# A change to a kernel

A Trainium2 kernel in raw Bass. Each change is traced through the code before it is run; then its result is given, and at the end why.

## The inputs

The reference program's inputs, by name, type and shape:

~~~text
x: float32 [32, 128, 128]
ctx_1024: float32 [32, 77, 128]
mask_Bx1xSxS2_ff1: float32 [32, 1, 128, 77]
L0_attn_Wq: float32 [128, 128]
L0_attn_Wk: float32 [128, 128]
L0_attn_Wv: float32 [128, 128]
L0_attn_Wo: float32 [128, 128]
L0_attn_gn_weight: float32 [128]
L0_attn_gn_bias: float32 [128]
L0_xattn_wq_w: float32 [128, 128]
L0_xattn_wq_b: float32 [128]
L0_xattn_wk_w: float32 [128, 128]
L0_xattn_wk_b: float32 [128]
L0_xattn_wv_w: float32 [128, 128]
L0_xattn_wv_b: float32 [128]
L0_xattn_wo_w: float32 [128, 128]
L0_xattn_wo_b: float32 [128]
L0_ffn_ln1_g: float32 [128]
L0_ffn_ln1_b: float32 [128]
L0_ffn_attn_w: float32 [128, 128]
L0_ffn_ln2_g: float32 [128]
L0_ffn_ln2_b: float32 [128]
L0_ffn_gate_w: float32 [8, 128]
L0_ffn_gate_proj: float32 [8, 512, 128]
L0_ffn_up_proj: float32 [8, 512, 128]
L0_ffn_down_proj: float32 [8, 128, 512]
L1_attn_W_write: float32 [128, 128]
L1_attn_W_read: float32 [128, 128]
L1_attn_decay: float32 []
L1_attn_log_alpha: float32 []
L1_xattn_Wq: float32 [128, 128]
L1_xattn_Wk: float32 [128, 128]
L1_xattn_Wv: float32 [128, 128]
L1_xattn_Wp: float32 [128, 128]
L1_xattn_bp: float32 [128]
L1_xattn_lq1: float32 [4]
L1_xattn_lk1: float32 [4]
L1_xattn_lq2: float32 [4]
L1_xattn_lk2: float32 [4]
L1_xattn_subln_w: float32 [8]
L1_ffn_Wg: float32 [8, 128]
L1_ffn_W1: float32 [8, 256, 128]
L1_ffn_W2: float32 [8, 128, 256]
L1_ffn_W3: float32 [8, 256, 128]
~~~

## The kernel

This version passes the check below. Parts that the changes do not touch are left out, as marked.

~~~python
import math
from collections import namedtuple
from contextlib import ExitStack
import concourse.bass as bass
import numpy as np
from concourse import mybir
F32 = mybir.dt.float32
F16 = mybir.dt.float16
BF16 = mybir.dt.bfloat16
I32 = mybir.dt.int32
ALU = mybir.AluOpType
ACT = mybir.ActivationFunctionType
# ... lines 13 to 15 left out
def build(nc, D, out):
    NB, S, C = D["x_tok"].shape[1], D["x_T"].shape[2], D["x_T"].shape[0]
    SK = D["ctx_T"].shape[2]
    GB = 4
    NG = NB // GB
    GN = GB * S
# ... lines 22 to 25 left out
    with ExitStack() as ctx:
# ... lines 27 to 31 left out
        x_tok = sb("x_tok_sb", [P, NB, C])
        x_Tp = sb("x_T_sb", [P, NB * S + 8])
        x_T = x_Tp[:, 8:].rearrange("p (b t) -> p b t", b=NB)
# ... lines 35 to 66 left out
        rows_d = nc.dram_tensor("choice_rows", (NB * S, C), F32, kind="Internal").ap()
        sums_d = nc.dram_tensor("choice_sums", (NB * S, C), F32, kind="Internal").ap()
# ... lines 69 to 74 left out
        def group(G):
            return slice(G * GB, (G + 1) * GB)
        def bank4(bank):
            return ps[:, bank, :].rearrange("p (b c) -> p b c", b=GB)
        def tokens_of(table, G):
            return table[G * GN:(G + 1) * GN, :].rearrange("(b t) c -> t b c", b=GB)
# ... lines 81 to 87 left out
        class Link:
            def __init__(self, e, done, before=0):
                self.e, self.done, self.n = e, done, before
            def __call__(self, ins):
                ins.then_inc(self.done, 1)
                self.n += 1
                self.e.wait_ge(self.done, self.n)
        L = signals("load", "proj x_T0 x_T1 picks cols mats decay x_tok later moe0 mask moe1")
# ... lines 96 to 99 left out
        normed = signal("x_normalized")
        LN_AT = {"ret": 0, "x0": NG, "moe": 2 * NG, "fin": 4 * NG, "mem": 5 * NG, "x1": 6 * NG, "choice": 7 * NG}
        NORMED = {"ret": 0, "x0": NG, "fin": 2 * NG, "mem": 3 * NG, "x1": 4 * NG, "choice": 5 * NG}
        xT_full, xT_free = signal("x_T_turned"), signal("x_T_renewed")
        RENEWED = {"ret": 0, "fin": NG, "mem": 2 * NG}
# ... lines 105 to 115 left out
        def layer_rstd(e, at, G):
            e.wait_ge(N.aggr, at + 1)
            e.tensor_scalar(veps[:, group(G)], mv[:, group(G), 1], EPS, None, ALU.add).then_inc(N.eps, 1)
            e.wait_ge(N.eps, at + 1)
            e.tensor_tensor(rstd[:, group(G)], veps[:, group(G)], minus_half[:, 0:GB], ALU.pow).then_inc(N.rstd, 1)
# ... lines 121 to 126 left out
        def x_tile(G):
            return lambda i: x_tok[:, G * GB + i, :]
        def turn(e, bank, src):
            for i in range(GB):
                ins = e.transpose(ps[:, bank, i * S:(i + 1) * S], src(i), ident)
            return ins
        def add_to_x(e, G, summand, times=1.0):
            return e.scalar_tensor_tensor(x_tok[:, group(G), :], x_tok[:, group(G), :], times, summand,
# ... lines 135 to 137 left out
        def loads_sync(e):
            e.dma_start(proj[:, :, :], D["proj"]).then_inc(L.proj, 16)
            e.dma_start(x_T[:, 0:16, :], D["x_T"][:, 0:16, :]).then_inc(L.x_T0, 16)
            e.dma_start(x_T[:, 16:32, :], D["x_T"][:, 16:32, :]).then_inc(L.x_T1, 16)
# ... lines 142 to 145 left out
            e.dma_start(x_tok[:, :, :], D["x_tok"]).then_inc(L.x_tok, 16)
# ... lines 147 to 174 left out
        def ret_tensor(e):
            def project(G, which):
# ... lines 177 to 180 left out
                if which == 0:
                    e.wait_ge(L.x_T0 if G < NG // 2 else L.x_T1, 16)
                    ins = e.matmul(ps[:, bank, :], W("ret_q"), x_T[:, group(G), :], start=True, stop=True)
                elif which == 1:
                    ins = e.matmul(ps[:, bank, :], W("ret_k"), x_T[:, group(G), :], start=True, stop=True)
                else:
                    for i in range(GB):
                        ins = e.matmul(ps[:, bank, i * S:(i + 1) * S], x_T[:, G * GB + i, :], W("ret_v"),
# ... lines 189 to 201 left out
            def values(b):
                G, i = divmod(b, GB)
                e.wait_ge(R.masked, 2 * b + 2)
                e.wait_ge(R.free7, 3 * G + 3)
                if G >= 2:
                    e.wait_ge(R.y_copied, G - 1)
                for j in range(2):
                    for g in range(4):
                        ins = e.matmul(ps[32 * g:32 * g + 32, 4 + G % 2, i * S:(i + 1) * S], vB[:, G % 2, i, g, j, :],
                                       aT[:, b % 2, g, j, :], start=j == 0, stop=j == 1)
                ins.then_inc(R.av, 1)
# ... lines 213 to 217 left out
            for b in range(NB + 1):
# ... lines 219 to 221 left out
                if b >= 1:
                    values(b - 1)
# ... lines 224 to 230 left out
            for G in range(NG + 2):
# ... lines 232 to 239 left out
                if G >= 2:
                    g = G - 2
                    e.wait_ge(normed, NORMED["ret"] + g + 1)
                    if g >= 2:
                        e.wait_ge(xT_free, RENEWED["ret"] + g - 1)
                    turn(e, 4 + g % 2, x_tile(g)).then_inc(xT_full, 1)
        def ret_vector(e):
# ... lines 247 to 282 left out
            e.wait_ge(L.x_tok, 16)
            for G in range(NG + 1):
                if G < NG:
                    e.wait_ge(R.out, G + 1)
                    add_to_x(e, G, bank4(G % 3)).then_inc(R.added, 1)
                    e.wait_ge(R.added, G + 1)
                    layer_stats(e, LN_AT["ret"] + G, G, x_tile(G))
                if G >= 1:
                    normalize(e, LN_AT["ret"] + G - 1, G - 1, x_tile(G - 1), x_tile(G - 1)).then_inc(normed, 1)
        def ret_scalar(e):
            def project(G, which):
# ... lines 294 to 299 left out
                if which == 0:
                    for j in range(2):
                        ins = e.activation(qB[:, s, j, :], ps[:, bank, :], ACT.Copy, scale=picks[:, j:j + 1])
                elif which == 1:
                    ins = e.copy(kT[:, s, :], ps[:, bank, :])
                else:
                    for i in range(GB):
# ... lines 307 to 309 left out
                        ins = e.copy(dst, ps[:, bank, i * C:(i + 1) * C].rearrange("p (g j d) -> p g j d", g=4, j=2))
                ins.then_inc(R.free7, 1)
            def affine(G):
                for b in range(G * GB, (G + 1) * GB):
                    ins = e.activation(yT[:, b, :], yT[:, b, :], ACT.Identity, scale=y_scale[:, b:b + 1],
# ... lines 315 to 321 left out
            for b in range(NB + 1):
                G, i = divmod(b, GB)
                if i == 0 and G >= 1:
                    e.wait_ge(R.av, b)
                    e.copy(yT[:, group(G - 1), :], bank4(4 + (G - 1) % 2)).then_inc(R.y_copied, 1)
# ... lines 327 to 332 left out
            for G in range(NG + 2):
                if G + 1 < NG:
                    affine(G + 1)
                if G >= 2:
                    g = G - 2
                    e.wait_ge(xT_full, RENEWED["ret"] + g + 1)
                    e.copy(x_T[:, group(g), :], bank4(4 + g % 2)).then_inc(xT_free, 1)
# ... lines 340 to 343 left out
        def ret_left(e):
            e.wait_ge(xT_free, RENEWED["ret"] + NG)
# ... lines 346 to 371 left out
        def jobs7(b):
            G, i = divmod(b, GB)
            jobs = ((("q", G + 1), ("k", G + 1)), (("V0", G + 1), ("V1", G + 1)), (("out", G - 1), ("V2", G + 1)),
                    (("renew", G - 2), None))[i]
            made = ("q", "k", "V0", "V1", "V2")
            return [job if job and (0 < job[1] < NG if job[0] in made else 0 <= job[1] < NG) else None for job in jobs]
        USE7 = {(what, 0): n for n, what in enumerate(("q", "k", "V0", "V1", "V2"))}
# ... lines 379 to 383 left out
        def x0_tensor(e):
            def job7(what, G):
# ... lines 386 to 388 left out
                if what == "q":
                    ins = e.matmul(ps[:, 7, :], W("x0_q"), x_T[:, group(G), :], start=True, stop=True)
                elif what == "k":
                    ins = e.matmul(ps[:, 7, 0:GB * SK], W("x0_k"), ctx_T[:, group(G), :], start=True, stop=True)
                elif what in ("V0", "V1", "V2"):
                    if what == "V0":
# ... lines 395 to 398 left out
                elif what == "out":
# ... lines 400 to 403 left out
                else:
                    e.wait_ge(normed, NORMED["x0"] + G + 1)
                    ins = turn(e, 7, x_tile(G))
# ... lines 407 to 428 left out
            def values(b):
                G, i = divmod(b, GB)
                e.wait_ge(X.exped, 2 * b + 2)
                if i == 0:
                    e.wait_ge(X.free7, USE7["V2", G] + 1)
                if b >= 2 and b % 2 == 0:
                    e.wait_ge(X.val_free, b // 2)
                for summing in range(2):
                    at = (2 * (b % 2) + summing) * S
                    for T in range(3):
                        for g in range(4):
                            ch = slice(32 * g, 32 * g + 32)
                            ins = e.matmul(ps[ch, 6, at:at + S],
                                           xmask[:, 4 if T else 3, ch] if summing else c_V[:, G % 2, T, i, ch],
                                           c_pT[:, b % 2, g, T, :], start=T == 0, stop=T == 2)
                ins.then_inc(X.val_full, 1)
# ... lines 445 to 450 left out
            for what in ("V0", "V1", "V2"):
                job7(what, 0)
            for b in range(X_LAST):
# ... lines 454 to 461 left out
                if 0 <= b - 1 < NB:
                    values(b - 1)
# ... lines 464 to 467 left out
        def x0_vector(e):
# ... lines 469 to 498 left out
            def add_up(G):
# ... lines 500 to 502 left out
                add_to_x(e, G, bank4(7)).then_inc(X.free7, 1)
                e.wait_ge(X.free7, n)
                layer_stats(e, LN_AT["x0"] + G, G, x_tile(G))
# ... lines 506 to 530 left out
        def x0_scalar(e):
            def job7(what, G):
# ... lines 533 to 536 left out
                if what == "q":
# ... lines 538 to 541 left out
                    ins = e.activation(c_qT[:, s, :], ps[:, 7, :], ACT.Identity, scale=Q_FACTOR, bias=qbias[:, 0:1])
                elif what == "k":
                    if G >= 2:
                        e.wait_ge(X.scored, 2 * GB * (G - 1))
                    for j in range(4):
                        ins = e.activation(c_kB[:, s, j, :, :], ps[:, 7, 0:GB * SK].rearrange("p (b k) -> p b k", b=GB),
                                           ACT.Identity, scale=picks[:, 2 + j:3 + j], bias=kbias[:, j:j + 1])
                elif what in ("V0", "V1", "V2"):
# ... lines 550 to 553 left out
                    for j in range(4):
# ... lines 555 to 557 left out
                        ins = e.copy(dst[:, :, :, j, :], src[:, :, :, j, :])
                else:
                    ins = e.copy(x_T[:, group(G), :], bank4(7))
                ins.then_inc(X.free7, 1)
            def exponentials(u):
# ... lines 563 to 566 left out
                e.activation(c_pT[:, b % 2, 2 * half:2 * half + 2, :, :].rearrange("p g t q -> p g (t q)"),
                             ps[:, 4:6, 0:3 * S], ACT.Exp, scale=-NEG).then_inc(X.exped, 1)
# ... lines 569 to 576 left out
            def normalized(G):
                e.wait_ge(X.shift, 2 * G + 2)
                for i in range(GB):
                    b = G * GB + i
                    ins = e.activation(x_tok[:, b, :], x_tok[:, b, :], ACT.Identity, scale=rstd[:, b:b + 1],
                                       bias=c_shift[:, b:b + 1])
                ins.then_inc(normed, 1)
            for what in ("q", "k", "V0", "V1", "V2"):
# ... lines 585 to 600 left out
        def x0_gpsimd(e):
# ... lines 602 to 612 left out
            def norm_shift(G):
                at = LN_AT["x0"] + G
                layer_rstd(e, at, G)
                e.tensor_scalar(c_shift[:, group(G)], mv[:, group(G), 0], -1.0, None, ALU.mult).then_inc(X.shift, 1)
                e.wait_ge(N.rstd, at + 1)
                e.wait_ge(X.shift, 2 * G + 1)
                e.tensor_tensor(c_shift[:, group(G)], c_shift[:, group(G)], rstd[:, group(G)],
# ... lines 620 to 624 left out
            for b in range(X_LAST):
# ... lines 626 to 628 left out
                if i == 1 and G < NG:
                    e.tensor_tensor(x_tok[:, group(G), :], x_tok[:, group(G), :],
# ... lines 631 to 635 left out
        def x0_sync(e):
            e.dma_start(c_mask[:, 0:GB, :], D["mask"][:, 0:GB, :]).then_inc(L.mask, 16)
            for G in range(2):
                e.dma_start(c_rep[:, G, :, :, :], D["ctx_win"][:, group(G), :, :]).then_inc(x0_in[G], 16)
            e.wait_ge(L.mask, 16)
            e.dma_start(c_mask[:, GB:, :], D["mask"][:, GB:, :]).then_inc(L.mask, 16)
            for G in range(NG - 2):
                e.wait_ge(X.full7, USE7["V2", G] + 1)
                e.dma_start(c_rep[:, G % 2, :, :, :], D["ctx_win"][:, group(G + 2), :, :]).then_inc(x0_in[G % 2], 16)
        def x0_left(e):
            e.wait_ge(X.free7, len(USE7))
        A_NAMES = ("nat_full nat_free split tr_full exped val_full sums_in val_free full2 free2 full3 free3 mT_full mT_free "
                   "keys z squares rms cN biased init lam rows_out sums_out")
        A, AB = second_life("x1", A_NAMES, R, R_END)
# ... lines 650 to 671 left out
        a_e2 = sb("x1_e2", [P, GN], scope=a1_scope)
        a_rr = sb("x1_rr", [P, GN], scope=a1_scope)
        a_cN = sb("x1_cN", [P, GN], scope=a1_scope)
        a1_scope.close()
# ... lines 676 to 682 stand in the diff
            first = table[:, 256 * att:256 * att + 256].rearrange("p (t j k) -> p j t k", t=2, j=4)
            return first, table[:, 512 + 52 * att:564 + 52 * att].rearrange("p (j k) -> p j k", j=4)
# ... lines 685 to 692 stand in the diff
            uses = {2: {("V0", 0): 0, ("V4", 0): 1, ("q", 0): 2}, 3: {("k", 0): 0, ("V1", 0): 1}}
            before = {}
            for w in range(-1, A_LAST):
                before[w] = len(uses[2]), len(uses[3])
                for bank, job in zip((2, 3), misc_of(w)):
                    if job:
                        uses[bank][job] = len(uses[bank])
# ... lines 700 to 705 left out
        def emptied(what, g):
            return A.free2 if (what, g) in USE2 else A.free3
        def fills(what, g):
# ... lines 709 to 715 stand in the diff
                if 0 <= w < NB:
                    e.wait_ge(A.exped, AB.exped + 4 * w + 3)
                if what == "q":
                    ins = e.matmul(ps[:, bank, :], W("x1_q"), x_T[:, group(g), :], start=True, stop=True)
                elif what == "k":
                    ins = e.matmul(ps[:, bank, 0:GB * SK], W("x1_k"), ctx_T[:, group(g), :], start=True, stop=True)
                elif what in ("V0", "V1"):
                    k0 = P * (what == "V1")
                    e.wait_ge(ctx_in[g % 2], 16 * (g // 2 + 1))
                    for i in range(GB):
                        ins = e.matmul(ps[:, bank, i * C:(i + 1) * C], ctx_r[:, g % 2, i, k0:k0 + P], W("x1_v"),
                                       start=True, stop=True)
                elif what == "V4":
                    for i in range(GB):
                        ins = e.matmul(ps[0:104, bank, i * C:(i + 1) * C], ctx_r[:, g % 2, i, 256:360], W("x1_v"),
                                       start=True, stop=True)
                elif what == "rms":
                    e.wait_ge(A.squares, AB.squares + 2 * g + 2)
                    ins = e.matmul(ps[:, bank, :], mean8, a_sq[:, :], start=True, stop=True)
                elif what == "out":
                    e.wait_ge(A.cN, AB.cN + g + 1)
                    for i in range(GB):
                        ins = e.matmul(ps[:, bank, i * C:(i + 1) * C], a_cN[:, i * S:(i + 1) * S], W("x1_o"),
                                       start=True, stop=True)
                else:
                    e.wait_ge(normed, NORMED["x1"] + g + 1)
                    ins = turn(e, bank, x_tile(g))
                ins.then_inc(filled(what, g), 1)
            def by_query(b, s, n, part):
                g, att = 2 * (1 - s % 2) + n, s // 2
                G, i = divmod(b, GB)
                u = 8 * b + 2 * s + n
                first, rest = heads_of(a_kB[32 * g:32 * g + 32, G % 2, i, :], att)
                q_g = a_qT[32 * g:32 * g + 32, G % 2, i * S:(i + 1) * S]
                to = ps[:, QUERY_BANKS[u % 3], 0:4 * SK].rearrange("p (j k) -> p j k", j=4)
                if part == 0:
                    if u >= 3:
                        e.wait_ge(A.nat_free, AB.nat_free + u - 2)
                    e.matmul(to[:, :, 0:64].rearrange("p j (t k) -> p j t k", t=2), q_g, first, start=True, stop=True)
                else:
                    e.matmul(to[:, :, 64:SK], q_g, rest, start=True, stop=True).then_inc(A.nat_full, 1)
# ... lines 757 to 781 left out
            def slot(w, s):
                asked, keyed = w + 1 < NB, 0 <= w < NB
                if asked:
                    by_query(w + 1, s, 0, 0)
# ... lines 786 to 792 stand in the diff
                    by_key(w, s, 1, False)
                    by_key(w, s, 1, True)
                if asked:
                    by_query(w + 1, s, 1, 1)
# ... lines 797 to 799 left out
            def values(b, att, summing):
                G, i = divmod(b, GB)
                if att == 0 and summing == 0:
                    e.wait_ge(A.exped, AB.exped + 4 * b + 4)
                    for what in ("V0", "V1", "V4"):
                        e.wait_ge(emptied(what, G), empties(what, G) + 1)
                    if b:
                        e.wait_ge(A.val_free, AB.val_free + b)
                terms = ((2 * att, 0, 0), (2 * att + 1, 1, 0), (4, 2 + att, 1 + att))
                dest = slice((2 * att + summing) * S, (2 * att + summing + 1) * S)
                for T, v, m in terms:
                    rows_T = slice(0, T_ROWS[T])
                    for g in range(4):
                        ch = slice(32 * g, 32 * g + 32)
                        ins = e.matmul(ps[ch, 6, dest],
                                       xmask[rows_T, m, ch] if summing else a_V[rows_T, G % 2, v, i, ch],
                                       a_pT[rows_T, b % 2, g, T, :], start=T == 2 * att, stop=T == 4)
                if att == 1 and summing == 1:
                    ins.then_inc(A.val_full, 1)
            def turn_peaks(b):
                if b:
                    e.wait_ge(A.exped, AB.exped + 4 * b)
                e.wait_ge(A.split, AB.split + 4 * b + 4)
                for g in range(4):
                    ins = e.matmul(ps[32 * g:32 * g + 32, 4, 0:S], a_part[:, b % 2, g, :], ident16[:, :],
# ... lines 825 to 831 stand in the diff
            e.wait_ge(A.init, AB.init + 3)
            for w in range(-1, A_LAST):
                if w + 1 < NB:
                    G = (w + 1) // GB
                    e.wait_ge(emptied("q", G), empties("q", G) + 1)
                    e.wait_ge(A.keys, AB.keys + G + 1)
                valued = 0 <= w - 1 < NB
                slot(w, 0)
# ... lines 840 to 858 stand in the diff
                e.wait_ge(A.nat_full, AB.nat_full + u + 1)
                if b >= 2:
                    e.wait_ge(A.split, AB.split + 4 * (b - 1))
# ... lines 862 to 864 left out
            def values_of(what, G):
                src = bank4(bank_of(what, G))
                e.wait_ge(filled(what, G), fills(what, G) + 1)
                if G >= 2:
                    e.wait_ge(A.val_full, AB.val_full + GB * (G - 1))
                if what == "V4":
                    for a in range(2):
                        ins = e.tensor_tensor(a_V[0:104, G % 2, 2 + a, :, :], src[0:104, :, :],
                                              xmask[0:104, 1 + a:2 + a, :].broadcast_to([104, GB, C]), ALU.mult)
                else:
                    ins = e.tensor_tensor(a_V[:, G % 2, int(what[1]), :, :], src,
                                          xmask[:, 0:1, :].broadcast_to([P, GB, C]), ALU.mult)
                ins.then_inc(emptied(what, G), 1)
# ... lines 878 to 884 left out
            def square_sum(G):
                e.wait_ge(filled("rms", G), fills("rms", G) + 1)
                e.tensor_tensor(a_rr[:, :], ps[:, bank_of("rms", G), :], a_e2[:, :], ALU.add).then_inc(
                    emptied("rms", G), 1)
            def scaled_context(G):
                e.wait_ge(A.rms, AB.rms + 2 * G + 2)
                if G:
                    e.wait_ge(filled("out", G - 1), fills("out", G - 1) + 1)
                e.scalar_tensor_tensor(a_cN[:, :], a_z[:, G % 2, :], sub_w[:, 0:1], a_rr[:, :], ALU.mult,
                                       ALU.mult).then_inc(A.cN, 1)
            def add_up(G):
                e.wait_ge(A.biased, AB.biased + G + 1)
                e.wait_ge(filled("out", G), fills("out", G) + 1)
# ... lines 898 to 904 stand in the diff
                for a in range(2):
# ... lines 906 to 913 stand in the diff
                chain(e.tensor_scalar(sub_w[:, :], col("subln_w"), 1.0 - LAM_INIT, None, ALU.mult))
                return
            for w in range(-1, A_LAST):
                G, i = divmod(w, GB)
                for s in range(4):
                    if w + 1 < NB:
                        peaks(w + 1, s, 0)
# ... lines 921 to 929 stand in the diff
                        values_of(*job)
                    if job and job[0] == "rms":
                        square_sum(job[1])
                    if job and job[0] == "out":
                        add_up(job[1])
# ... lines 935 to 947 stand in the diff
                    if G >= 2:
                        e.wait_ge(A.tr_full, AB.tr_full + 4 * GB * (G - 1))
                    e.mul(a_qT[:, G % 2, :], src, 0.5).then_inc(emptied(what, G), 1)
                elif what == "k":
                    if G:
                        e.wait_ge(A.keys, AB.keys + G)
                    e.copy(a_kT[:, :, :], src[:, 0:GB * SK].rearrange("p (b k) -> p b k", b=GB)).then_inc(
# ... lines 955 to 960 stand in the diff
                e.wait_ge(A.tr_full, AB.tr_full + 4 * b + s + 1)
                if b >= 2:
                    e.wait_ge(A.val_full, AB.val_full + b - 1)
                T = 0 if s < 2 else 2
                ins = e.activation(a_pT[:, b % 2, gs, T:T + 2, :],
                                   ps[:, 2 + 2 * pair:4 + 2 * pair, 0:2 * S].rearrange("p g (t q) -> p g t q", t=2),
                                   ACT.Exp)
                if s < 2:
                    ins = e.activation(a_pT[0:104, b % 2, gs, 4, :], ps[0:104, 2 + 2 * pair:4 + 2 * pair, 2 * S:3 * S],
                                       ACT.Exp)
                ins.then_inc(A.exped, 1)
            def squares(G):
                g = G % 2
                e.wait_ge(A.z, AB.z + 2 * GB * (G + 1))
                if G:
                    e.wait_ge(emptied("rms", G - 1), empties("rms", G - 1) + 1)
                e.activation(a_sq[:, :], a_z[:, g, :], ACT.Square).then_inc(A.squares, 1)
                e.activation(a_e2[:, :], a_LL[:, g, :], ACT.Square, scale=math.sqrt(EPS)).then_inc(A.squares, 1)
            def sums(b):
# ... lines 980 to 983 left out
                e.copy(a_L[:, b % 2, :, :], ps[:, 6, :].rearrange("p (a t q) -> p a t q", a=2, t=2)[:, :, 1, :]).then_inc(
                    A.sums_in, 1)
            def peaks_in(b):
# ... lines 987 to 989 left out
                e.copy(a_mT[:, b % 2, :], ps[:, 4, 0:S]).then_inc(A.mT_free, 1)
            if early:
                misc("k", 0)
                e.wait_ge(A.init, AB.init + 7)
                e.activation(lw[:, 10:12], lw[:, 8:10], ACT.Exp).then_inc(A.lam, 1)
                return
# ... lines 996 to 1017 stand in the diff
                if G >= 2:
                    e.wait_ge(A.tr_full, AB.tr_full + 4 * GB * (G - 1))
                for j in js:
# ... lines 1021 to 1052 left out
            if early == "tables":
# ... lines 1054 to 1063 left out
                e.wait_ge(L.later, LATER)
                return
            if early:
                spread_keys(0, early)
# ... lines 1068 to 1074 stand in the diff
                if i == 0 and 0 <= G - 1 < NG:
                    e.tensor_tensor(x_tok[:, group(G - 1), :], x_tok[:, group(G - 1), :],
                                    rows[:, 1:2, :].broadcast_to([P, GB, C]), ALU.add).then_inc(A.biased, 1)
                if w + 1 < NB:
                    split(w + 1)
                if i == 3 and 0 < G + 2 < NG:
                    spread_keys(G + 2, range(0, 2))
                if i in (0, 1) and 0 < G + 1 < NG:
                    spread_keys(G + 1, range(3 * i + 2, 3 * i + 5))
        def x1_early_sync(e):
            for G in range(2):
                e.dma_start(ctx_r[:, G, :, :], D["ctx_rep"][:, group(G), :]).then_inc(ctx_in[G], 16)
        def x1_sync(e):
            for G in range(NG):
                if G + 2 < NG:
                    e.wait_ge(filled("V4", G), fills("V4", G) + 1)
                    e.dma_start(ctx_r[:, G % 2, :, :], D["ctx_rep"][:, group(G + 2), :]).then_inc(ctx_in[G % 2], 16)
                e.wait_ge(normed, NORMED["x1"] + G + 1)
                e.dma_start(tokens_of(rows_d, G), x_tok[:, group(G), :]).then_inc(A.rows_out, 16)
                e.dma_start(tokens_of(sums_d, G), x_tok[:, group(G), :]).then_inc(A.sums_out, 16)
        def x1_left(e):
            e.wait_ge(emptied("renew", NG - 1), empties("renew", NG - 1) + 1)
        Y, YB = second_life("mem", "chain act mask wc_full wc v_full v s_full s out added", X, X_END)
        y_scope = ExitStack()
        wc = sb("mem_wc", [P, P], scope=y_scope)
        m_sm = sb("mem_scalars", [P, 6], scope=y_scope)
        mT = sb("mem_mask", [P, P], scope=y_scope)
        mT0 = sb("mem_exp", [P, P], scope=y_scope)
        vC = sb("mem_v", [P, 2, GB, C], scope=y_scope)
# ... lines 1104 to 1106 left out
        def memory_sync(e):
            x1_early_sync(e)
            e.dma_start(w1, D["w1_T"]).then_inc(L.moe1, 16)
            e.dma_start(w3, D["w3_T"]).then_inc(L.moe1, 16)
# ... lines 1111 to 1122 stand in the diff
                        e.wait_ge(Y.v, YB.v + G - 1)
                    for i in range(GB):
                        ins = e.matmul(ps[:, s, i * C:(i + 1) * C], x_T[:, G * GB + i, :], wc[:, :],
                                       start=True, stop=True)
                    ins.then_inc(Y.v_full, 1)
                    if G >= 2:
                        e.wait_ge(Y.s, YB.s + G - 1)
                    for i in range(GB):
                        c0 = 8 + (G * GB + i) * S
# ... lines 1132 to 1138 stand in the diff
                    e.wait_ge(Y.v, YB.v + g + 1)
                    if g >= 2:
                        e.wait_ge(Y.added, YB.added + g - 1)
                    for i in range(GB):
# ... lines 1143 to 1153 stand in the diff
            x1_scalar(e, early=True)
            e.wait_ge(Y.chain, YB.chain + 2)
# ... lines 1156 to 1176 stand in the diff
            e.tensor_scalar(wc[:, :], ps[:, 7, 0:P], m_sm[:, 4:5], None, ALU.mult).then_inc(Y.wc, 1)
            e.wait_ge(Y.mask, YB.mask + 1)
            for G in range(NG + 2):
                if G < NG:
                    s = G % 2
                    e.wait_ge(Y.s_full, YB.s_full + G + 1)
                    if G >= 2:
                        e.wait_ge(Y.out, YB.out + G - 1)
                    e.tensor_tensor(sM[:, s, :, :], bank4(2 + s), mT[:, :].unsqueeze(1).broadcast_to([P, GB, S]),
                                    ALU.mult).then_inc(Y.s, 1)
                if 1 <= G <= NG:
                    g = G - 1
                    e.wait_ge(Y.out, YB.out + g + 1)
                    add_to_x(e, g, bank4(4 + g % 2), 2.0).then_inc(Y.added, 1)
                    e.wait_ge(Y.added, YB.added + g + 1)
                    layer_stats(e, LN_AT["mem"] + g, g, x_tile(g))
# ... lines 1193 to 1198 stand in the diff
                x1_gpsimd(e, early=range(G, G + 1))
                layer_rstd(e, LN_AT["mem"] + G, G)
        def memory_left(e):
            e.wait_ge(xT_free, RENEWED["mem"] + NG)
# ... lines 1203 to 1209 left out
        rows_out = [M.rows_out0, M.rows_out1, M.rows_out2]
# ... lines 1211 to 1257 left out
        def dense_tensor(e):
            for k in range(NG + 2):
                if k < NG:
# ... lines 1261 to 1264 left out
                    turn(e, s, lambda i: n1_t[:, s, i, :]).then_inc(M.t1, 1)
                if k >= 2:
# ... lines 1267 to 1270 left out
                    turn(e, 4 + G % 2, lambda i: n2_t[:, G % 3, i, :]).then_inc(M.t2, 1)
# ... lines 1272 to 1287 left out
        def dense_vector(e):
            layer_stats(e, AT1[0], 0, x_tile(0))
            for k in range(NG + 2):
                if k < NG:
                    if k >= 2:
                        e.wait_ge(M.t1, k - 1)
                    normalize(e, AT1[k], k, x_tile(k), lambda i: n1_t[:, k % 2, i, :]).then_inc(M.n1, 1)
                if k >= 2:
                    G = k - 2
                    if G >= 3:
                        e.wait_ge(rows_out[G % 3], 16 * (G // 3))
# ... lines 1299 to 1301 left out
                if k + 1 < NG:
                    layer_stats(e, AT1[k + 1], k + 1, x_tile(k + 1))
                if 1 <= k <= NG:
# ... lines 1305 to 1307 left out
                    e.tensor_tensor(hB[:, G % 3, :, :], bank4(2 + s), x_tok[:, group(G), :], ALU.add)
                    add_to_x(e, G, bank4(2 + s), 2.0).then_inc(M.xh, 1)
                    e.wait_ge(M.xh, G + 1)
                    layer_stats(e, AT2[G], G, lambda i: hB[:, G % 3, i, :])
        def dense_scalar(e):
            for k in range(NG + 2):
                if k < NG:
# ... lines 1315 to 1317 left out
                    e.activation(nT[:, k % 2, :, :], bank4(k % 2), ACT.Identity, scale=col("ln1_g"),
                                 bias=col("ln1_b")).then_inc(M.nT, 1)
                if k >= 2:
# ... lines 1321 to 1324 left out
                    e.activation(tT[:, G % 2, :], ps[:, 4 + G % 2, :], ACT.Identity, scale=col("ln2_g"),
# ... lines 1326 to 1336 left out
        def dense_sync(e):
            for G in range(NG):
                e.wait_ge(M.n2, G + 1)
                e.dma_start(tokens_of(moe_rows, G), n2_t[:, G % 3, :, :]).then_inc(rows_out[G % 3], 16)
# ... lines 1341 to 1454 left out
        def route_scalar(e):
            e.wait_ge(M.chain, DIFF)
            e.activation(lo_t[:, 1, :], lo_t[:, 0, :], ACT.Exp).then_inc(M.ex, 1)
# ... lines 1458 to 1512 left out
        def tiles_scalar(e):
            def turn_out(j):
# ... lines 1515 to 1517 left out
                e.activation(xgT[:, j % NX, :], ps[:, 6, 0:P], ACT.Identity, scale=col("ln2_g"),
                             bias=col("ln2_b")).then_inc(M.xT, 1)
            def weights_in(j):
# ... lines 1521 to 1523 left out
                e.copy(tile_w[:, j % 2, 0, :], gate_f[:, bass.ds(at, I0)])
                e.copy(tile_w[:, j % 2, 1, :], up_f[:, bass.ds(at, I0)]).then_inc(M.wide, 1)
# ... lines 1526 to 1553 left out
        def tiles_gpsimd(e):
# ... lines 1555 to 1560 left out
            for i in range(3):
                e.wait_ge(rows_out[i], 16 * len(range(i, NG, 3)))
# ... lines 1563 to 1574 left out
        def mix_sync(e):
            for i in range(NX):
                e.wait_ge(scattered[i], 16 * len(range(i, NT, NX)))
            for G in range(NG):
                if G >= 4:
                    e.wait_ge(M.mixed, 2 * (G - 3))
                for k in range(2):
                    e.dma_start(y2[:, G % 4, k, :, :],
                                tokens_of(moe_y[k * NB * S:(k + 1) * NB * S, :], G)).then_inc(y_in[G % 4], 16)
        def mix_vector(e):
            for G in range(NG):
# ... lines 1586 to 1588 left out
                for i in range(GB):
                    b = G * GB + i
                    ins = e.scalar_tensor_tensor(x_tok[:, b, :], y2[:, G % 4, 1, i, :], weight[:, 1, b:b + 1],
                                                 x_tok[:, b, :], ALU.mult, ALU.add)
                ins.then_inc(M.mixed, 1)
                e.wait_ge(M.mixed, 2 * G + 2)
                layer_stats(e, LN_AT["fin"] + G, G, x_tile(G))
        def mix_tensor(e):
            for G in range(NG):
                e.wait_ge(normed, NORMED["fin"] + G + 1)
                if G >= 2:
                    e.wait_ge(xT_free, RENEWED["fin"] + G - 1)
                turn(e, G % 2, x_tile(G)).then_inc(xT_full, 1)
        def mix_scalar(e):
            def scale(G):
                e.wait_ge(y_in[G % 4], 32 * (G // 4 + 1))
                for i in range(GB):
                    b = G * GB + i
                    ins = e.activation(y2[:, G % 4, 0, i, :], y2[:, G % 4, 0, i, :], ACT.Identity,
                                       scale=weight[:, 0, b:b + 1])
                ins.then_inc(M.scaled, 1)
            def normalized(G):
                e.wait_ge(M.shift, 2 * G + 2)
                for i in range(GB):
                    b = G * GB + i
                    ins = e.activation(x_tok[:, b, :], x_tok[:, b, :], ACT.Identity, scale=rstd[:, b:b + 1],
                                       bias=fin_shift[:, b:b + 1])
                ins.then_inc(normed, 1)
            def renew(G):
                e.wait_ge(xT_full, RENEWED["fin"] + G + 1)
                e.copy(x_T[:, group(G), :], bank4(G % 2)).then_inc(xT_free, 1)
            for G in range(NG + 3):
                if G < NG:
                    scale(G)
                if 0 <= G - 2 < NG:
                    normalized(G - 2)
                if 0 <= G - 3 < NG:
                    renew(G - 3)
        def mix_gpsimd(e):
            for G in range(NG):
                at = LN_AT["fin"] + G
                layer_rstd(e, at, G)
                e.tensor_scalar(fin_shift[:, group(G)], mv[:, group(G), 0], -1.0, None, ALU.mult).then_inc(M.shift, 1)
                e.wait_ge(N.rstd, at + 1)
                e.wait_ge(M.shift, 2 * G + 1)
                e.tensor_tensor(fin_shift[:, group(G)], fin_shift[:, group(G)], rstd[:, group(G)],
                                ALU.mult).then_inc(M.shift, 1)
        def moe_left(e):
            e.wait_ge(xT_free, RENEWED["fin"] + NG)
# ... lines 1638 to 1688 left out
        def select_tensor(e):
            e.wait_ge(L.later, LATER)
            for j in range(JR):
                ins = e.matmul(ps[:, 0, 0:TW], gate_pad[:, JR - 1 - j:JR - 1 - j + P],
                               x_T[:, BJ * j:BJ * (j + 1), :], start=j == 0, stop=j == JR - 1)
# ... lines 1694 to 1825 left out
        def select_scalar(e):
            e.wait_ge(Z.edge, 1)
            e.activation(eS[:, :], sA[:, :], ACT.Exp, bias=edge[:, NE1 + 1:NE1 + 2]).then_inc(Z.exp, 1)
# ... lines 1829 to 1881 left out
        def experts_scalar(e):
            for x in range(NE1):
                e.wait_ge(Z.xg_turned, x + 1)
                e.copy(c_xgT[:, x, :], ps[:, 4, :]).then_inc(Z.xT, 1)
                src = ps[:, 5, x * TILES * NE1:(x + 1) * TILES * NE1].rearrange("p (i e) -> p i e", e=NE1)
                e.wait_ge(Z.w_full, x + 1)
                e.activation(wS[:, x, :], src[:, :, x], ACT.Exp, bias=edge[:, x:x + 1]).then_inc(Z.w, 1)
# ... lines 1889 to 1893 left out
        def experts_vector(e):
# ... lines 1895 to 1913 left out
            for G in range(NG + 1):
                if G < NG:
                    e.wait_ge(back[G], 16)
                    layer_stats(e, at + G, G, x_tile(G))
                if G >= 1:
                    normalize(e, at + G - 1, G - 1, x_tile(G - 1), x_tile(G - 1)).then_inc(normed, 1)
        def experts_gpsimd(e):
            def gather(x):
                if x >= NXG:
                    e.wait_ge(Z.xg_turned, x - NXG + 1)
                for i in range(TILES):
                    n = x * TILES + i
                    e.indirect_dma_start(
                        out=c_xg[:, x % NXG, i, :], out_offset=None, in_=rows_d,
# ... lines 1928 to 1938 left out
            e.wait_ge(A.rows_out, AB.rows_out + 16 * NG)
            for x in range(NXG - 1):
                gather(x)
            e.wait_ge(A.sums_out, AB.sums_out + 16 * NG)
# ... lines 1943 to 1951 left out
        def experts_sync(e):
            e.wait_ge(Z.added, 16 * TILES * NE1)
            for G in range(NG):
                e.dma_start(x_tok[:, group(G), :], tokens_of(sums_d, G)).then_inc(back[G], 16)
            for G in range(NG):
                e.wait_ge(normed, NORMED["choice"] + G + 1)
                e.dma_start(out[:, group(G), :], x_tok[:, group(G), :]).then_inc(stored, 16)
# ... lines 1959 to 2079 left out
def kernel(**inputs):
# ... lines 2081 to 2083 left out
    B, S, C = i["x"].shape
# ... lines 2085 to 2128 left out
~~~

## The check

Each version is built for the chip and then run in the instruction-level simulator with its race detector on. The run must end, and the outputs must be finite and agree with the reference within bounds. A version can fail by a data race, a semaphore race, a deadlock, NaN or inf, wrong values, a read of memory that it has not written, or a refusal by the build. The simulator fills memory that was never written with NaN and refuses most reads of bytes that still belong to an earlier tile.

## Change 1, to the kernel above

~~~diff
--- before.py
+++ after.py
@@ -676,7 +676,7 @@
         ctx_in = [signal("ctx_even_landed"), signal("ctx_odd_landed")]
         LAM_INIT = 0.8 - 0.6 * math.exp(-0.3 * 4)
         T_ROWS = (P, P, P, P, 104)
-        A_LAST = NB + 6
+        A_LAST = NB + 8
         def keys_of(table, g, T):
             return table[32 * g:32 * g + 32, P * T:P * T + T_ROWS[T]]
         def heads_of(table, att):
@@ -685,8 +685,8 @@
         QUERY_BANKS = (0, 1, 7)
         def misc_of(w):
             G, i = divmod(w, GB)
-            jobs = ((("q", G + 1), ("V4", G)), (("V0", G + 1), ("renew", G - 2)),
-                    (("rms", G - 1), ("V1", G + 1)), (("out", G - 1), ("k", G + 2)))[i]
+            jobs = ((("q", G + 1), ("V4", G)), (("V0", G + 1), ("out", G - 2)),
+                    (("rms", G - 1), ("V1", G + 1)), (("renew", G - 2), ("k", G + 2)))[i]
             made = ("q", "k", "V0", "V1", "V4")
             return [(what, g) if (0 < g < NG if what in made else 0 <= g < NG) else None for what, g in jobs]
         def count_misc():
@@ -709,7 +709,7 @@
             return AB.full2 + USE2[what, g] if (what, g) in USE2 else AB.full3 + USE3[what, g]
         def empties(what, g):
             return AB.free2 + USE2[what, g] if (what, g) in USE2 else AB.free3 + USE3[what, g]
-        def x1_tensor(e, early=False):
+        def x1_tensor(e, early=None):
             def misc(w, what, g):
                 bank = bank_of(what, g)
                 e.wait_ge(emptied(what, g), empties(what, g))
@@ -786,7 +786,10 @@
                 if keyed:
                     by_key(w, s, 0, False)
                     by_key(w, s, 0, True)
-                if asked:
+                if asked and s % 2:
+                    by_query(w + 1, s, 0, 1)
+                    by_query(w + 1, s, 1, 0)
+                elif asked:
                     by_query(w + 1, s, 1, 0)
                     by_query(w + 1, s, 0, 1)
                 if keyed:
@@ -825,7 +828,7 @@
                                    start=True, stop=True)
                 ins.then_inc(A.mT_full, 1)
             if early:
-                for what in ("k", "V0", "V1", "V4"):
+                for what in early:
                     misc(-1, what, 0)
                 return
             misc(-1, "q", 0)
@@ -840,19 +843,19 @@
                 slot(w, 1)
                 if valued:
                     values(w - 1, 0, 0)
-                    values(w - 1, 0, 1)
                 slot(w, 2)
                 slot(w, 3)
                 for job in misc_of(w):
                     if job:
                         misc(w, *job)
                 if valued:
+                    values(w - 1, 0, 1)
                     values(w - 1, 1, 0)
                 if w + 1 < NB:
                     turn_peaks(w + 1)
                 if valued:
                     values(w - 1, 1, 1)
-        def x1_vector(e, early=False):
+        def x1_vector(e, early=None):
             def peaks(b, s, n):
                 g, att = 2 * (1 - s % 2) + n, s // 2
                 u = 8 * b + 2 * s + n
@@ -898,7 +901,11 @@
                 add_to_x(e, G, bank4(bank_of("out", G))).then_inc(emptied("out", G), 1)
                 e.wait_ge(emptied("out", G), empties("out", G) + 1)
                 layer_stats(e, LN_AT["x1"] + G, G, x_tile(G))
-            if early:
+            if early == "values":
+                for what in ("V0", "V1", "V4"):
+                    values_of(what, 0)
+                return
+            if early == "scalars":
                 chain = Link(e, A.init, AB.init + 3)
                 e.wait_ge(L.later, LATER)
                 e.wait_ge(A.init, AB.init + 3)
@@ -906,8 +913,6 @@
                     chain(e.tensor_tensor(lw[:, 4 * a:4 * a + 4], lams[:, 2 * a, :], lams[:, 2 * a + 1, :], ALU.mult))
                 for a in range(2):
                     chain(e.tensor_reduce(lw[:, 8 + a:9 + a], lw[:, 4 * a:4 * a + 4], AX.X, ALU.add))
-                for what in ("V0", "V1", "V4"):
-                    values_of(what, 0)
                 e.wait_ge(A.lam, AB.lam + 1)
                 chain(e.tensor_scalar(lw[:, 8:9], lw[:, 10:11], LAM_INIT, -1.0, ALU.add, ALU.mult))
                 chain(e.tensor_tensor(neg_lam[:, :], lw[:, 8:9], lw[:, 11:12], ALU.add))
@@ -921,9 +926,9 @@
                         peaks(w + 1, s, 1)
                     if s == 0 and 0 <= w - 2 < NB:
                         products(w - 2)
-                    if s == 0 and i == 3 and 0 <= G - 1 < NG:
-                        scaled_context(G - 1)
-                if i == 0 and 0 <= G - 2 < NG:
+                    if s == 3 and i == 0 and 0 <= G - 2 < NG:
+                        scaled_context(G - 2)
+                if i == 2 and 0 <= G - 2 < NG:
                     normalize(e, LN_AT["x1"] + G - 2, G - 2, x_tile(G - 2), x_tile(G - 2)).then_inc(normed, 1)
                 for job in misc_of(w):
                     if job and job[0] in ("V0", "V1", "V4"):
@@ -935,13 +940,7 @@
         def x1_scalar(e, early=False):
             def misc(what, G):
                 src = ps[:, bank_of(what, G), :]
-                if what not in ("q", "k", "rms", "renew"):
-                    return
-                if what == "rms":
-                    e.wait_ge(emptied(what, G), empties(what, G) + 1)
-                    e.activation(a_rr[:, :], a_rr[:, :], ACT.Ln).then_inc(A.rms, 1)
-                    e.wait_ge(A.rms, AB.rms + 2 * G + 1)
-                    e.activation(a_rr[:, :], a_rr[:, :], ACT.Exp, scale=-0.5).then_inc(A.rms, 1)
+                if what not in ("q", "k", "renew"):
                     return
                 e.wait_ge(filled(what, G), fills(what, G) + 1)
                 if what == "q":
@@ -955,6 +954,12 @@
                         emptied(what, G), 1)
                 else:
                     e.copy(x_T[:, group(G), :], bank4(bank_of(what, G))).then_inc(emptied(what, G), 1)
+            def log_of_squares(G):
+                e.wait_ge(emptied("rms", G), empties("rms", G) + 1)
+                e.activation(a_rr[:, :], a_rr[:, :], ACT.Ln).then_inc(A.rms, 1)
+            def inverse_root(G):
+                e.wait_ge(A.rms, AB.rms + 2 * G + 1)
+                e.activation(a_rr[:, :], a_rr[:, :], ACT.Exp, scale=-0.5).then_inc(A.rms, 1)
             def exponentials(b, s):
                 pair = s % 2
                 gs = slice(2 * pair, 2 * pair + 2)
@@ -996,22 +1001,22 @@
             misc("q", 0)
             for w in range(-1, A_LAST):
                 G, i = divmod(w, GB)
-                if 0 <= w < NB:
-                    for s in range(4):
+                for s in range(4):
+                    if 0 <= w < NB:
                         exponentials(w, s)
-                jobs = [job for job in misc_of(w) if job]
-                for job in jobs:
-                    if job[0] != "rms":
+                    if s == 1 and i == 0 and 0 <= G - 2 < NG:
+                        inverse_root(G - 2)
+                for job in misc_of(w):
+                    if job:
                         misc(*job)
+                if i == 3 and 0 <= G - 1 < NG:
+                    log_of_squares(G - 1)
                 if w + 1 < NB:
                     peaks_in(w + 1)
                 if 0 <= w - 1 < NB:
                     sums(w - 1)
                 if i == 1 and 0 <= G - 1 < NG:
                     squares(G - 1)
-                for job in jobs:
-                    if job[0] == "rms":
-                        misc(*job)
         def x1_gpsimd(e, early=None):
             def spread_keys(G, js):
                 e.wait_ge(emptied("k", G), empties("k", G) + 1)
@@ -1068,7 +1073,7 @@
                 return
             for w in range(-1, A_LAST):
                 G, i = divmod(w, GB)
-                if i == 0 and 0 <= G - 2 < NG:
+                if i == 2 and 0 <= G - 2 < NG:
                     layer_rstd(e, LN_AT["x1"] + G - 2, G - 2)
                 if 0 <= w - 2 < NB:
                     combine(w - 2)
@@ -1111,12 +1116,16 @@
             e.dma_start(w2, D["w2_T"]).then_inc(L.moe1, 16)
         def memory_tensor(e):
             e.matmul(ps[:, 7, 0:P], W("w_write"), W("w_read"), start=True, stop=True).then_inc(Y.wc_full, 1)
-            x1_tensor(e, early=True)
-            for what in ("V1", "V4"):
-                e.wait_ge(emptied(what, 0), empties(what, 0) + 1)
+            x1_tensor(e, early=("k",))
+            e.wait_ge(emptied("k", 0), empties("k", 0) + 1)
             e.wait_ge(Y.wc, YB.wc + 1)
             e.wait_ge(setup, EDGE)
-            for G in range(NG + 1):
+            def turn_back(g):
+                e.wait_ge(normed, NORMED["mem"] + g + 1)
+                if g >= 2:
+                    e.wait_ge(xT_free, RENEWED["mem"] + g - 1)
+                turn(e, 6 + g % 2, x_tile(g)).then_inc(xT_full, 1)
+            for G in range(NG + 3):
                 if G < NG:
                     s = G % 2
                     if G >= 2:
@@ -1132,7 +1141,7 @@
                         ins = e.matmul(ps[:, 2 + s, i * S:(i + 1) * S], x_Tp[:, c0 - 1:c0 - 1 + S],
                                        x_T[:, G * GB + i, :], start=True, stop=True)
                     ins.then_inc(Y.s_full, 1)
-                if G >= 1:
+                if 1 <= G <= NG:
                     g = G - 1
                     s = g % 2
                     e.wait_ge(Y.s, YB.s + g + 1)
@@ -1143,11 +1152,10 @@
                         ins = e.matmul(ps[:, 4 + s, i * C:(i + 1) * C], sM[:, s, i, :], vC[:, s, i, :],
                                        start=True, stop=True)
                     ins.then_inc(Y.out, 1)
-            for g in range(NG):
-                e.wait_ge(normed, NORMED["mem"] + g + 1)
-                if g >= 2:
-                    e.wait_ge(xT_free, RENEWED["mem"] + g - 1)
-                turn(e, 6 + g % 2, x_tile(g)).then_inc(xT_full, 1)
+                if G == NG:
+                    x1_tensor(e, early=("V0", "V1", "V4"))
+                if G >= 3:
+                    turn_back(G - 3)
         def memory_scalar(e):
             e.activation(m_sm[:, 0:1], col("decay"), ACT.Exp, scale=-1.0).then_inc(Y.act, 1)
             e.activation(m_sm[:, 4:5], col("log_alpha"), ACT.Exp).then_inc(Y.act, 1)
@@ -1156,21 +1164,23 @@
             e.activation(m_sm[:, 3:4], m_sm[:, 2:3], ACT.Ln).then_inc(Y.act, 1)
             e.wait_ge(Y.act, YB.act + 3)
             e.activation(mT0[:, :], diffs, ACT.Exp, scale=m_sm[:, 3:4]).then_inc(Y.act, 1)
-            for G in range(NG):
-                s = G % 2
-                e.wait_ge(Y.v_full, YB.v_full + G + 1)
-                if G >= 2:
-                    e.wait_ge(Y.out, YB.out + G - 1)
-                e.copy(vC[:, s, :, :], bank4(s)).then_inc(Y.v, 1)
-            for g in range(NG):
-                e.wait_ge(xT_full, RENEWED["mem"] + g + 1)
-                e.copy(x_T[:, group(g), :], bank4(6 + g % 2)).then_inc(xT_free, 1)
+            for G in range(NG + 3):
+                if G < NG:
+                    s = G % 2
+                    e.wait_ge(Y.v_full, YB.v_full + G + 1)
+                    if G >= 2:
+                        e.wait_ge(Y.out, YB.out + G - 1)
+                    e.copy(vC[:, s, :, :], bank4(s)).then_inc(Y.v, 1)
+                if G >= 3:
+                    g = G - 3
+                    e.wait_ge(xT_full, RENEWED["mem"] + g + 1)
+                    e.copy(x_T[:, group(g), :], bank4(6 + g % 2)).then_inc(xT_free, 1)
         def memory_vector(e):
             e.wait_ge(Y.act, YB.act + 1)
             chain = Link(e, Y.chain, YB.chain)
             chain(e.tensor_scalar(m_sm[:, 1:2], m_sm[:, 0:1], 1.0, None, ALU.add))
             chain(e.reciprocal(m_sm[:, 2:3], m_sm[:, 1:2]))
-            x1_vector(e, early=True)
+            x1_vector(e, early="scalars")
             e.wait_ge(Y.act, YB.act + 4)
             e.tensor_tensor(mT[:, :], mT0[:, :], causal, ALU.mult).then_inc(Y.mask, 1)
             e.wait_ge(Y.wc_full, YB.wc_full + 1)
@@ -1193,6 +1203,7 @@
                 if G >= 2:
                     g = G - 2
                     normalize(e, LN_AT["mem"] + g, g, x_tile(g), x_tile(g)).then_inc(normed, 1)
+            x1_vector(e, early="values")
         def memory_gpsimd(e):
             x1_gpsimd(e, early="tables")
             for G in range(NG):
~~~

### Trace

1. The diff in order.
 - `A_LAST` goes from NB+6 to NB+8.
 - `misc_of` swaps `out` (bank 2, i=3, group G-1, to bank 3, i=1, G-2) with `renew` (bank 3, i=1, to bank 2, i=3, G-2). This moves uses of full2/free2 and full3/free3.
 - `x1_tensor` takes a tuple `early`. `slot` reorders the query parts for odd s (banks 0, 1, 7). `values(w-1,0,1)` moves behind the misc jobs (bank 6).
 - `x1_vector` splits early work into "scalars" and "values". `scaled_context` moves to i=0, s=3, G-2, and `normalize` to i=2.
 - `x1_scalar` splits the rms work into `log_of_squares` (i=3) and `inverse_root` (i=0, after s=1), on `a_rr` and A.rms.
 - gpsimd `layer_rstd` moves from i=0 to i=2.
 - `memory_tensor` does only k early, interleaves `turn_back` (banks 6, 7) and does V0, V1, V4 at G==NG. `memory_scalar` interleaves the x_T copies. `memory_vector` does "values" last.

2. Sizes. The loads of `x_T[:, 16:32]` give NB=32, so NG=8. Then w runs from -1 to 39. The last `out`, g=7, is at w=37, the last `normalize` at w=38 and the last `renew` at w=39. `A_LAST`=40 covers all three.

3. Do the interleaved x_T copies in the memory phase overwrite columns still to be read? At tensor trip G, `x_Tp[:, c0 - 1:c0 - 1 + S]` reaches at most the last column of group G-1, while `turn_back(G - 3)` leads to a copy into group G-3. At G=3 the copy hits group 0, last read by the S matmul of trip 1. The copy waits `xT_full`, incremented by a later transpose, and the Trainium skill's tensor engine page states that matmuls complete in program order. At G=10, group 7 is copied after all reads. No overwrite.

4. PSUM in the memory phase. k(0) uses bank 3, and `e.wait_ge(emptied("k", 0), ...)` precedes the first write to banks 2+s. At G=8 the wait `Y.s >= YB.s+8` covers the vector reads of banks 2 and 3 before V0 and V1 write them. V4 waits free2 for V0, emptied by the vector after its own loop. That loop needs Y.out up to g=7, issued before V0 in trip 8, and never needs `turn_back`. The scalar meanwhile waits for xT_full, which holds up nobody that the vector needs: all of Y.v is given by trip 7. Bank 7 is read for wc before `Y.wc`, which the tensor awaits. These accesses close.

5. Does "values" at the end find `xmask` ready? "scalars" ran earlier on the same engine and waited `L.later` at `LATER`, and then `A.init` at +3, the same level that `x1_tensor` takes before its loop. The chain counts remain consecutive, and the removed V work incremented free2/free3 rather than A.init. This closes.

6. `slot` for odd s. n=0 part 1 now precedes n=1 part 0. The `nat_full` increments still come in the order u, u+1, and the two units use different banks of (0, 1, 7). Part 0's wait `nat_free >= u-2` concerns unit u-3, already filled. `values(...,0,1)` still ends its own accumulation group before the next begins in bank 6, and val_full is still on (1,1). Both close.

7. The rms chain for g. squares are at w=4g+5, the rms matmul and `square_sum` at 4g+6, Ln at 4g+7, Exp at 4g+8 after s=1, `scaled_context` at 4g+8 after s=3, and the out matmul at 4g+9. For g=0 that is 5, 6, 7, 8, 8, 9. The next `square_sum`, w=10, follows the read of `a_rr` at w=8: it waits for the rms matmul of w=10, which the tensor issues after its wait on `A.cN` for the out matmul of w=9. The guard on `a_z` against `combine` lies in left-out lines; its next writes come for w=4g+10, after `scaled_context` in trip order.

8. Who else consumes the moved `normed`? `x1_sync` is unchanged and printed whole. Per G it does:
 - `e.wait_ge(filled("V4", G), ...)`, then the DMA of `D["ctx_rep"]` for group G+2;
 - `e.wait_ge(normed, NORMED["x1"] + G + 1)`, then the two row stores.
 So the load for group 3 is issued in trip 1, after trip 0 has seen `normed` for group 0.

9. When is group 3 needed? `misc_of(9)`: G=2, i=1, giving ("V0", 3) and ("out", 0). The tensor runs them in that order. misc for V0 executes `e.wait_ge(ctx_in[g % 2], 16 * (g // 2 + 1))`, which is ctx_in[1] >= 32. The early load of group 1 gives 16, and only the load of group 3 supplies the other 16.

10. When is `normed` for group 0 raised? The vector's `normalize` for G-2=0 with i==2 is at w=10. It needs the statistics from `add_up(0)`, a job of w=9. `add_up` waits `filled("out", 0)`, which the tensor issues after V0(3) in the same w=9. Nothing else increments `normed` in this phase: the base count NORMED["x1"]=4*NG takes in all earlier phases.

11. Is the circle real? Tensor at w=9: V0(3) waits ctx_in[1]=32. Sync: the group 3 load stands behind `normed` for group 0. Vector: `normalize(0)` stands behind `add_up(0)`, which waits for out(0). Tensor: out(0) stands behind V0(3). The circle closes whatever the speeds.

12. Check against the old order, to see that the wait values are read correctly. There, out(0) was at w=7 (i=3, G-1) and `normalize(0)` at w=8 (i=0, G-2), both before V0(3) at w=9. Sync could then issue the load in time. The change put `normed` two trips later, past the first need.

13. Could something fail earlier? Up to w=9 the memory phase and the x1 waits traced above stay ordered. The stop at w=9 is certain on every schedule, whereas the unseen `combine` guard is only an open point. The forecast is a deadlock among tensor, vector and sync over the ctx_rep load for group 3.

Verdict before the run: it deadlocks (chance of passing: 3 in 100).

### Result

The version deadlocked.

~~~text
DeadlockException: Deadlock detected!
simulate(): machine quiescent with 23 timeline(s) still parked — deadlock:
  Core 0: PE waits for SP, SP waits for DVE, DVE waits for PE.
  Core 0: PE is stuck at I-8585 (Matmult, kernel.py:726): ctx_odd_landed (Sem164) is 16 and must be >= 32. SP I-142 (DMACopy, kernel.py:1096) would add 16, but comes 2 instructions after I-139, where SP is stuck; 2 more instructions would add to it.
  Core 0: SP is stuck at I-139 (DMACopy, kernel.py:1098): x_normalized (Sem117) is 32 and must be >= 33. DVE I-15073 (TensorScalarPtr, kernel.py:125) would add 1, but comes 34 instructions after I-15026, where DVE is stuck; 15 more instructions would add to it.
  Core 0: DVE is stuck at I-15026 (EventSemaphore, just before kernel.py:878): ret_moments (Sem128) is 11 and must be >= 12. PE I-8588 (Matmult, kernel.py:726) would add 1, but comes 3 instruct
~~~

## Trying a fix

Steps 9 to 11 found this circle: PE's `ctx_odd_landed` 16 against 32 is V0(3) at w=9, and SP's `x_normalized` 32 against 33 is group 0's store. DVE stops one job before `add_up(0)`, at `values_of` for V0(3). Each store must follow the next trip's load.

~~~diff
--- before.py
+++ after.py
@@ -1091,11 +1091,13 @@
                 e.dma_start(ctx_r[:, G, :, :], D["ctx_rep"][:, group(G), :]).then_inc(ctx_in[G], 16)
         def x1_sync(e):
-            for G in range(NG):
+            for G in range(NG + 1):
                 if G + 2 < NG:
                     e.wait_ge(filled("V4", G), fills("V4", G) + 1)
                     e.dma_start(ctx_r[:, G % 2, :, :], D["ctx_rep"][:, group(G + 2), :]).then_inc(ctx_in[G % 2], 16)
-                e.wait_ge(normed, NORMED["x1"] + G + 1)
-                e.dma_start(tokens_of(rows_d, G), x_tok[:, group(G), :]).then_inc(A.rows_out, 16)
-                e.dma_start(tokens_of(sums_d, G), x_tok[:, group(G), :]).then_inc(A.sums_out, 16)
+                if G >= 1:
+                    g = G - 1
+                    e.wait_ge(normed, NORMED["x1"] + g + 1)
+                    e.dma_start(tokens_of(rows_d, g), x_tok[:, group(g), :]).then_inc(A.rows_out, 16)
+                    e.dma_start(tokens_of(sums_d, g), x_tok[:, group(g), :]).then_inc(A.sums_out, 16)
         def x1_left(e):
             e.wait_ge(emptied("renew", NG - 1), empties("renew", NG - 1) + 1)
~~~

The load of group g now follows only `normed` up to group g-4, raised at w=4g-6, while V0(g) needs it at w=4g-3. Group 3 waits for no `normed` of this phase. Trips 1 to NG store all eight groups, so both store counts stay at 16*NG. The V4 wait still guards each `ctx_r` half. The remaining risk is a fault past w=9 that the deadlock hid, likely around the guard in `combine`. Chance of passing: 84 in 100.

The patched version passed the check.

The pass confirms that moving each store one trip later opens the circle; the patched version was not run on a chip. It cures the fault and keeps the whole change. For groups 0 to 4 the store of group g now also stands behind the wait for V4(g+1), but V4(g+1) is filled at w=4g+4, before `normed` for g at w=4g+10, so this closes no new circle. "Each store must follow the next trip's load" is too wide: trips 6 and 7 load nothing, so it holds for groups 0 to 4, and only while loads and stores share one queue.

## Why change 1 failed

The deciding rule comes from the code: each queue stops at an unmet wait, so a load issued behind a store's wait inherits that wait. Before the change `normed` for group 0 came at w=8, one trip before V0(3), and that alone protected the load. A chip would hang too (not run). The Trainium skill's page on debugging hangs names an unsatisfiable set of semaphore waits as a cause.

The trace in hindsight. Steps 8 to 11 decided it, and their numbers hold. Step 11 places the vector behind `add_up(0)`. That dependence holds, but DVE stops earlier in the same trip, so the circle is shorter than drawn. Step 12's recount stands. Step 7 left the `a_z` guard against `combine` open on left-out lines. The deadlock does not reach that question, though the patched version keeps those lines and passed.

To carry over. When a software pipeline's consumer stages move later, check every queue that mixes prefetch loads with stores waiting on those stages: find the trip where the blocked load is first needed and compare it with the trip that now raises the store's semaphore.
